# A change to a kernel

A Trainium2 kernel in raw Bass. Each change is traced through the code before it is run; then its result is given, and at the end why.

## The inputs

From the reference program:

~~~python
kernel_name = 'mk_adaln_attn_ffn_d1_seqx_r4_74dc9a'
~~~

The reference program's inputs, by name, type and shape:

~~~text
x: float32 [64, 64, 256]
itok_B_0_15: int32 [64]
itok_B_0_3: int32 [64]
L0_cond_weight: float32 [16, 256, 256]
L0_cond_bias: float32 [16, 256]
L0_attn_Wq: float32 [256, 256]
L0_attn_bq: float32 [256]
L0_attn_Aq: float32 [8, 256]
L0_attn_Bq: float32 [256, 8]
L0_attn_Wk: float32 [256, 256]
L0_attn_bk: float32 [256]
L0_attn_Ak: float32 [8, 256]
L0_attn_Bk: float32 [256, 8]
L0_attn_Wv: float32 [256, 256]
L0_attn_bv: float32 [256]
L0_attn_Av: float32 [8, 256]
L0_attn_Bv: float32 [256, 8]
L0_attn_Wo: float32 [256, 256]
L0_attn_bo: float32 [256]
L0_attn_Ao: float32 [8, 256]
L0_attn_Bo: float32 [256, 8]
L0_attn_rezero: float32 [1]
L0_cond2_lora_A: float32 [4, 16, 256]
L0_cond2_lora_B: float32 [4, 256, 16]
L0_cond2_lang_embed: float32 [4, 256]
L0_ffn_Ws1: float32 [256, 1024]
L0_ffn_bs1: float32 [1024]
L0_ffn_Ws2: float32 [512, 256]
L0_ffn_bs2: float32 [256]
L0_ffn_We1: float32 [12, 256, 1536]
L0_ffn_be1: float32 [12, 1536]
L0_ffn_We2: float32 [12, 768, 256]
L0_ffn_be2: float32 [12, 256]
L0_ffn_Wr: float32 [256, 12]
L0_ffn_br: float32 [12]
~~~

## The kernel

This version passes the check below. Parts that the changes do not touch are left out, as marked.

~~~python
import numpy as np
import concourse.bass as bass
from concourse import mybir
from contextlib import ExitStack
P = 128
B, S, D = 64, 64, 256
H, HD = 16, 16
NCAT, NLANG, RANK, LR = 16, 4, 16, 8
NE, HR, HS = 12, 768, 512
TAU = 1.5
TOK = B * S
NT = TOK // P
KC = D // P
U = 2 * P
# ... lines 15 to 21 stand in the diff
NJ, NJS = HR // 2 // P, HS // 2 // P
CW = 2 * P
UNITS = NE * NJ + NJS
# ... lines 25 to 35 stand in the diff
    f32, bf16, i32, u32 = mybir.dt.float32, mybir.dt.bfloat16, mybir.dt.int32, mybir.dt.uint32
    ALU, ACT, AX = mybir.AluOpType, mybir.ActivationFunctionType, mybir.AxisListType
    ds = bass.ds
    a = args
    out_rows = out
    ctx = ExitStack()
    with ctx:
        def sb(name, shape, dt=f32):
            return ctx.enter_context(nc.sbuf_tensor(name, shape, dt))
# ... lines 45 to 51 stand in the diff
            col[name] = consts[:, at:at + n]
            at += n
        ident = col["ident"]
        w1m = sb("w1_merged", [P, UNITS * CW])
        w1b = sb("w1_bias", [P, UNITS * P], bf16)
        langB = sb("lang_rows", [P, B], bf16)
        lrows = sb("token_rows", [P, NT, TWP])
        ltT = sb("token_rows_T", [P, TOK])
# ... lines 60 to 66 stand in the diff
        bs2_bc = sb("bs2_bc", [P, D])
        ws2 = sb("ws2", [P, HS // P, D])
        sh_x = sb("unit_rows_T", [P, 2, U])
        sh_lang = sb("unit_lang", [P, 2, U // S], bf16)
        arena = sb("arena", [P, SCRATCH + NT * D])
# ... lines 72 to 94 left out
        cond_w = [cut(2, KC, D) for _ in range(2)]
        cT = cut(KC, P)
        qT = cut(KC, P)
        kD = cut(KC, 2, P)
# ... lines 99 to 106 stand in the diff
        x2T = cut(KC, P)
        trow = cut(2, NLANG, RANK)
        lrow = cut(NLANG, NE)
        smax = cut(H)
        rsum = cut(H)
        wm = [cut(KC, D) for _ in range(4)]
# ... lines 113 to 126 left out
        lang_hot = cut(NT, NLANG)
        lang_tmp = cut(B)
        ali_f = cut(ALI)
        ali = cut(ALI // 2).bitcast(bf16)
        ba = sb("ba", [P, KC, NLR + 32])
# ... lines 132 to 140 stand in the diff
        r_n, r_tiles, r_end, r_base, r_one = [cut(NE) for _ in range(5)]
        r_et = cut(NS, NE)
        r_cmp = r_et.rearrange("p t e -> p (t e)")[:, 0:NE * NT].rearrange("p (e t) -> p e t", e=NE)
        r_ef = cut(NS)
        chosen = cut(NT * NE // 2).bitcast(bf16)
        zero_row = be2_bc[:, 0:TWP]
# ... lines 147 to 161 left out
        s_row = [cut(TWP) for _ in range(RING)]
# ... lines 163 to 166 left out
        w1x = [cut(NJ * CW) for _ in range(2)]
        w1bx = [cut(NJ * P // 2) for _ in range(2)]
        gated_be2 = [cut(D) for _ in range(2)]
        cut = Cut(stage)
# ... lines 171 to 177 stand in the diff
        d_be1, d_ws2 = sem("d_be1"), sem("d_ws2")
# ... lines 179 to 185 stand in the diff
         t_ps, t_sb, tT_ps, tT_sb, lg_sb, kept_t, kept_x2) = [sem(n) for n in (
             "c_ps c_ok cT_ps cT_sb xbo_sb xres_sb q_ps q_sb kv_ps k_sb v_sb s_ps max_sb shift_sb "
# ... lines 188 to 194 stand in the diff
        d_add = sem("d_add")
        w1x_ok, w1bx_ok, wide_ok = [sem(f"w1x_ok{j}") for j in range(NJ)], sem("w1bx_ok"), sem("wide_ok")
        (rowT_ps, rowT_sb, h_ps, g_ok, act_ok, gb_ok, y_ps, y_ok) = [sem(n) for n in (
            "rowT_ps", "rowT_sb", "h_ps", "g_ok", "act_ok", "gb_ok", "y_ps", "y_ok")]
        d_out_low, d_out_high, d_dummy = [sem(n) for n in ("d_out_low", "d_out_high", "d_dummy")]
        shx_ok, sh_ps, shg_ok, sha_ok, shy_ps, comb_ok = [sem(n) for n in (
            "shx_ok", "sh_ps", "shg_ok", "sha_ok", "shy_ps", "comb_ok")]
        first_loads = [
# ... lines 203 to 213 stand in the diff
        low_tiles = 2 * overlap[0]
        assert low_tiles * D >= NE * E2 - SCRATCH
        def copy_first(engine, copy, t, s, j):
            e = engine.value_load(expert_of[0:1, ds(t, 1)], min_val=0, max_val=NE - 1)
            copy(w1x[s % 2][:, j * CW:(j + 1) * CW], w1m[:, ds(e * (NJ * CW) + j * CW, CW)]).then_inc(w1x_ok[j], 1)
        n_merge = UNITS
        block = ctx.enter_context(nc.Block())
# ... lines 221 to 250 stand in the diff
            load_be1(0)
            load_tile(2, False)
            load_first(2, first_of(0, 2))
            load_tile(3, True)
            sp.dma_start(ws2[:, :, :].rearrange("p k n -> p (k n)"), a["ws2"]).then_inc(d_ws2, 16)
            for i in range(1, 3):
                load_tile(i + 3, i == 2)
                sp.wait_ge(merge_ps, i)
                load_first(i - 1, first_of(0, i - 1))
            def two_steps(e, more):
                i = 2 * e + 3
                load_tile(i + 3, False)
                sp.wait_ge(l_sum, e + 1)
                load_be1(e + 1)
                if more:
                    for j in (0, 1):
                        sp.wait_ge(merge_ps, 3 * e + (j + 3))
                        load_first(j, first_of(e + 1, j))
                load_tile(i + 4, True)
                if more:
                    sp.wait_ge(merge_ps, 3 * e + 5)
# ... lines 272 to 277 left out
            sp.wait_ge(lg_sb, NT)
            sp.wait_ge(kept_t, NT)
            sp.wait_ge(kept_x2, NT)
            sp.wait_ge(tT_sb, NT)
            def store_out(n, d_out):
                sp.wait_ge(comb_ok, n + 1)
                sp.dma_start(out_rows[ds(n * P, P), :], x2res[:, ds(n * D, D)]).then_inc(d_out, 16)
            def load_second(e):
                sp.dma_start(arena[:, ds(e * E2, E2)], a["we2"][ds(e, 1), :, :].rearrange("o p n -> (o p) n")
                             ).then_inc(d_w2, 16)
# ... lines 288 to 291 left out
            sp.wait_ge(d_out_low, 16 * low_tiles)
            for e in overlap:
                load_second(e)
            with sp.Fori(overlap[0], NT // 2 - 2) as u:
                for v in range(2):
                    store_out(2 * u + v, d_out_high)
            sp.wait_ge(r_done, 1)
            sp.dma_start(be2_bc[:, :], a["L0_ffn_be2"].rearrange("e n -> (e n)").partition_broadcast(P)
# ... lines 300 to 323 stand in the diff
                pool.wait_ge(d_x[s], turn(i, odd))
                if not (isinstance(i, int) and i < 2):
                    pool.wait_ge(x2_sb, i - 1)
                nc.gpsimd.tensor_tensor(x_res[s], x_in[s][:, 0:D], bo_rz, ALU.add).then_inc(xbo_sb, 1)
            def residual_c(i, odd):
                s = int(odd)
                pool.wait_ge(c_ok, i + 1)
                pool.wait_ge(xbo_sb, i + 1)
                nc.gpsimd.tensor_tensor(x_res[s], x_res[s], c_sb, ALU.add).then_inc(xres_sb, 1)
            def keep(i, odd):
                pool.wait_ge(x2_sb, i + 1)
                nc.gpsimd.tensor_tensor(x2res[:, ds(i * D, D)], x2[int(odd)], bs2_bc[:, :], ALU.add).then_inc(kept_x2, 1)
# ... lines 336 to 338 left out
            def cut_bias(g, units, dst):
# ... lines 340 to 342 left out
                nc.gpsimd.tensor_tensor(l_ps[:, 0:n], l_ps[:, 0:n], l_be1[:, 0:n], ALU.add).then_inc(l_sum, 1)
                pool.wait_ge(l_sum, g + 1)
                nc.gpsimd.tensor_tensor(l_high[:, 0:n], l_ps[:, 0:n], col["past_high"].to_broadcast([P, n]),
                                        ALU.mult).then_inc(l_cut, 1)
                pool.wait_ge(l_cut, 4 * g + 1)
                nc.gpsimd.tensor_tensor(l_rest[:, 0:n], l_ps[:, 0:n], l_high[:, 0:n], ALU.subtract).then_inc(l_cut, 1)
                pool.wait_ge(l_cut, 4 * g + 2)
                nc.gpsimd.tensor_tensor(l_mid[:, 0:n], l_rest[:, 0:n], col["past_mid"].to_broadcast([P, n]),
                                        ALU.mult).then_inc(l_cut, 1)
# ... lines 352 to 381 stand in the diff
            with pool.Fori(0, NE) as e:
                tile_steps(2 * e + 3, True)
                tile_steps(2 * e + 4, False)
                cut_bias(e + 1, NJ, w1b[:, ds(e * (NJ * P), NJ * P)])
            for i in range(2 * NE + 3, NT):
# ... lines 387 to 416 stand in the diff
            for t in range(2):
                copy_last(t)
            pool.wait_ge(d_out_low, 16 * low_tiles)
            pool.wait_ge(d_out_high, 16 * (NT - low_tiles))
            for t in range(NS):
                if t + 2 < NS:
                    pool.wait_ge(h_ps, 2 * t + 2)
# ... lines 424 to 434 stand in the diff
                act.wait_ge(merge_ps, n + 1)
                if cut_before is not None:
                    act.wait_ge(l_cut, cut_before)
                copy(w1m[:, ds(at_col, CW)], ps[:, 6, 0:CW])
                copy(l_ps[:, j * P:(j + 1) * P], ps[:, 6, CW:CW + P]).then_inc(merge_sb, 1)
            act.wait_ge(s_sp1, 1)
            copy(wr[0:NLR + NLANG, :], ps[0:NLR + NLANG, 6, 0:NE]).then_inc(s_sp1c, 1)
# ... lines 442 to 451 left out
            def exps(i):
                act.wait_ge(shift_sb, i + 1)
                nc.scalar.activation(probs, probs, ACT.Exp).then_inc(prob_sb, 1)
            def pT_copy(i):
                act.wait_ge(pT_ps, 2 * i + 1)
                copy(probsT[:, 0:4, :].rearrange("p a n -> p (a n)"), ps[:, 0, :]).then_inc(pTa_sb, 1)
# ... lines 458 to 463 left out
            def tT_copy(i):
                act.wait_ge(tT_ps, i + 1)
                copy(ltT[:, ds(i * P, P)], ps[:, 7, 0:P]).then_inc(tT_sb, 1)
# ... lines 467 to 498 left out
            def unit_copy(u, half):
                copy(sh_x[:, half, :], ltT[:, ds(u * U, U)])
                copy(sh_lang[:, half, :], langB[:, ds(u * (U // S), U // S)]).then_inc(shx_ok, 1)
# ... lines 502 to 522 left out
            def widen(t, s, arrived):
                act.wait_ge(d_row[s], arrived)
# ... lines 525 to 528 left out
                copy(s_wide[s % 2][:, P:2 * P].rearrange("p (d n) -> p d n", n=BW),
                     s_row[s][:, NLR:TWP].unsqueeze(1).to_broadcast([P, P // BW, BW])).then_inc(wide_ok, 1)
# ... lines 531 to 543 left out
            act.wait_ge(sh_ps, 2 * (TOK // U))
# ... lines 545 to 553 left out
        def _(dve):
            links = [0]
            def link(ins):
                links[0] += 1
                ins.then_inc(chain, 1)
                dve.wait_ge(chain, links[0])
            V = nc.vector
            dve.wait_ge(d_first, ALL_FIRST)
            V.tensor_copy(ali, ali_f).then_inc(s_const, 1)
            V.tensor_copy(tri_b[:, :], col["tri"]).then_inc(s_const, 1)
            V.tensor_copy(lang_tmp, lang_b[:, :])
            link(V.tensor_copy(lang_f, lang_i[:, :]))
            V.tensor_scalar(langB[:, :], lang_tmp, col["lang_row"], col["one_row"], ALU.is_equal, ALU.add)
            for lang in range(NLANG):
                V.tensor_scalar(lang_hot[:, :, lang], lang_f, float(lang), None, ALU.is_equal)
            dve.wait_ge(s_zero, 3)
            for s in range(2):
                for h in range(2):
                    V.tensor_copy(vD[s][:, :, :, 32 + h],
                                  col["kv"][:, h:h + 1].unsqueeze(2).to_broadcast([P, 2, 8]))
# ... lines 574 to 582 stand in the diff
                if n < 3:
                    ins.then_inc(s_mrgc, 1)
                else:
                    link(ins)
                    V.tensor_scalar(flat, flat, rz, None, ALU.mult).then_inc(s_mrgc, 1)
            def c_add(i, odd):
                s = int(odd)
                dve.wait_ge(c_ps, i + 1)
                dve.wait_ge(d_cb[s], 2 * turn(i, odd))
                if not isinstance(i, int) or i > 0:
                    dve.wait_ge(xres_sb, i)
                V.tensor_tensor(c_sb, ps[:, 5, 0:D], cond_bias[s], ALU.add).then_inc(c_ok, 1)
# ... lines 595 to 612 left out
            def shift(i):
                dve.wait_ge(s_ps, i + 1)
                V.tensor_reduce(smax.rearrange("p (g h) -> p g h", g=4), scores, AX.X, ALU.max).then_inc(max_sb, 1)
# ... lines 616 to 618 left out
                V.tensor_tensor(probs.rearrange("p (g h k) -> p g h k", g=4, k=S), scores,
                                smax.rearrange("p (g h) -> p g h", g=4).unsqueeze(3).to_broadcast([P, 4, 4, S]),
                                ALU.subtract).then_inc(shift_sb, 1)
            def pT_copy(i):
                dve.wait_ge(pT_ps, 2 * i + 2)
                V.tensor_copy(probsT[:, 4:8, :].rearrange("p a n -> p (a n)"), ps[:, 1, :]).then_inc(pTv_sb, 1)
            o_acc = ps[:, 2, 0:8 * 34].rearrange("p (a n) -> p a n", n=34)
            def normalize(i):
# ... lines 627 to 629 left out
                V.tensor_tensor(onorm.rearrange("p (a h d) -> p a h d", h=2, d=HD),
                                o_acc[:, :, 0:32].rearrange("p a (h d) -> p a h d", h=2),
                                rsum.rearrange("p (a h) -> p a h", h=2).unsqueeze(3).to_broadcast([P, 8, 2, HD]),
                                ALU.mult).then_inc(o_sb, 1)
            def x2_add(i, odd):
# ... lines 635 to 639 left out
                V.tensor_tensor(x2[s], ps[:, 7, 0:D], x_res[s], ALU.add).then_inc(x2_sb, 1)
            def lang_routers():
                dve.wait_ge(s_sp1c, 1)
                V.tensor_tensor(r_lang[0:TW, :].rearrange("p (l n) -> p l n", l=NLANG),
                                wr[0:TW, :].unsqueeze(1).to_broadcast([TW, NLANG, NE]),
                                col["block"][0:TW, :].rearrange("p (l n) -> p l n", l=NLANG),
                                ALU.mult).then_inc(r_lang_ok, 1)
            def router_consts():
# ... lines 648 to 651 left out
                V.tensor_scalar(e_bc.rearrange("p l n -> p (l n)"),
                                ps[:, 6, KC * NLANG * NE:(KC + 1) * NLANG * NE], 1.0 / TAU, None,
                                ALU.mult).then_inc(ar_sb, 1)
# ... lines 655 to 660 left out
            def t_mask(i):
# ... lines 662 to 668 left out
                V.tensor_tensor(trow, t_all[:, :, 0:RANK].unsqueeze(1).to_broadcast([P, 2, NLANG, RANK]),
                                hot.unsqueeze(1).unsqueeze(3).to_broadcast([P, 2, NLANG, RANK]), ALU.mult).then_inc(t_sb, 1)
            def logit_sum(i):
                dve.wait_ge(t_sb, i + 1)
                V.tensor_reduce(logits[:, ds(i, 1), :].rearrange("p o n -> p (o n)"),
                                lrow.rearrange("p l n -> p n l"), AX.X, ALU.add).then_inc(lg_sb, 1)
            def tile_steps(i, odd, first=False):
# ... lines 676 to 683 left out
                if not first:
                    t_mask(i - 1)
                normalize(i)
                if two_more:
                    c_add(i + 2, odd)
# ... lines 689 to 697 stand in the diff
            tile_steps(0, False, first=True)
            router_consts()
            tile_steps(1, True)
# ... lines 701 to 719 left out
            def chosen_experts():
                V.tensor_tensor(chosen.rearrange("p (t e) -> p t e", e=NE), r_m1, r_m2, ALU.add).then_inc(r_chosen, 1)
                V.tensor_tensor(r_d, r_max2, r_max1, ALU.subtract).then_inc(r_gap, 1)
            def expert_bases():
# ... lines 724 to 729 left out
                link(V.tensor_tensor_scan(r_end, r_one, r_tiles, 0.0, ALU.mult, ALU.add))
                link(V.tensor_tensor(r_base, r_end, r_tiles, ALU.subtract))
            def slot_bases():
                link(V.scalar_tensor_tensor(out=r_a, in0=r_base.unsqueeze(1).to_broadcast([P, NT, NE]),
                                            scalar=float(P), in1=ps[:, 6, 0:NT * NE].rearrange("p (t e) -> p t e", e=NE),
# ... lines 735 to 743 stand in the diff
                link(V.reciprocal(gate[:, 0, :], r_s))
                V.tensor_tensor(gate[:, 1, :], gate[:, 0, :], r_d, ALU.mult).then_inc(r_gates, 1)
            def tile_experts():
                link(V.tensor_tensor(r_et, r_base.unsqueeze(1).to_broadcast([P, NS, NE]),
                                     col["slot_tile"].unsqueeze(2).to_broadcast([P, NS, NE]), ALU.is_le))
                link(V.tensor_reduce(r_ef, r_et, AX.X, ALU.add))
                V.tensor_scalar(expert_of[:, :], r_ef[0:1, :], -1.0, None, ALU.add).then_inc(r_done, 1)
            def sh_multiply(u, half):
                for hf in range(2):
                    dve.wait_ge(shg_ok, 2 * u + (hf + 1))
                    V.tensor_tensor(sh_aT[half][:, 2 * hf:2 * hf + 2, :].rearrange("p k n -> p (k n)"), ps[:, hf, :],
                                    sh_g[hf], ALU.mult).then_inc(sha_ok, 1)
            def combine(u, v, half):
                n = 2 * u + v
                dve.wait_ge(shy_ps, n + 1)
                V.tensor_tensor(x2res[:, ds(n * D, D)], x2res[:, ds(n * D, D)], ps[:, 4 + v, half * D:(half + 1) * D],
                                ALU.add).then_inc(comb_ok, 1)
# ... lines 761 to 766 left out
            dve.wait_ge(d_zero, 16)
# ... lines 768 to 777 left out
            sh_multiply(2, 0)
            expert_bases()
            slot_bases()
            for v in range(2):
# ... lines 782 to 811 stand in the diff
                V.tensor_copy(s_rowT[s % 2], ps[:, 7, 0:P])
                V.tensor_copy(s_langT[s % 2], ps[:, 7, P:2 * P]).then_inc(rowT_sb, 1)
            def multiply(t, s, hf):
                dve.wait_ge(g_ok, 2 * t + (hf + 1))
                V.tensor_tensor(actT_sb[s % 2][:, hf, :], ps[:, hf, 0:HH], g_sb[hf], ALU.mult).then_inc(act_ok, 1)
            def gate_bias(t, s):
# ... lines 818 to 820 left out
                V.tensor_scalar(gated_be2[s % 2], be2_bc[:, ds(e * D, D)], s_row[s][:, W_COL:W_COL + 1], None,
                                ALU.mult).then_inc(gb_ok, 1)
            def add_bias(t, s):
                dve.wait_ge(y_ps, t + 1)
                dve.wait_ge(gb_ok, t + 1)
                if not (isinstance(t, int) and t < YR):
                    dve.wait_ge(d_add, 16 * t - 16 * (YR - 1))
                V.scalar_tensor_tensor(out=y_sb[s % YR], in0=ps[:, 4 + s % 2, 0:D],
                                       scalar=s_row[s][:, W_COL:W_COL + 1], in1=gated_be2[s % 2],
                                       op0=ALU.mult, op1=ALU.add).then_inc(y_ok, 1)
# ... lines 831 to 843 left out
            dve.wait_ge(sh_ps, 2 * (TOK // U))
# ... lines 845 to 847 left out
            dve.wait_ge(d_be2, 16)
            routed_tiles(0, first=True)
            with dve.Fori(1, NS // RING) as q:
                routed_tiles(q)
            routed_tiles(NS // RING, last=True)
            add_bias(NS - 1, (NS - 1) % RING)
# ... lines 854 to 871 stand in the diff
                for c in range(KC):
                    mm(ps[:, 6, c * n:(c + 1) * n], a_rows[:, c * P:(c + 1) * P], r_lang[0:NLR, :], start=True, stop=True)
                mm(ps[:, 6, KC * n:(KC + 1) * n], ones_f[NLR:TW, :], r_lang[NLR:TW, :], start=True,
                   stop=True).then_inc(ar_ps, 1)
            def condition(i, odd):
                s = int(odd)
                pe.wait_ge(d_x[s], turn(i, odd))
                pe.wait_ge(d_cw[s], 2 * turn(i, odd))
                if not isinstance(i, int) or i > 0:
                    pe.wait_ge(q_sb, i)
                for b in range(2):
                    for k in range(KC):
                        last = mm(ps[b * S:(b + 1) * S, 5, 0:D], xT[s][:, k, b * S:(b + 1) * S],
                                  cond_w[s][:, b, k, :], start=(k == 0), stop=(k == KC - 1))
                last.then_inc(c_ps, 1)
            def c_transpose(i):
                pe.wait_ge(c_ok, i + 1)
# ... lines 889 to 896 stand in the diff
                def transposed(w, bank, at):
                    for m in range(KC):
                        for k in range(KC):
                            last = mm(ps[:, bank, at + m * P:at + (m + 1) * P], wm[w][:, k, m * P:(m + 1) * P], cT[:, k, :],
# ... lines 901 to 906 stand in the diff
                        for k in range(KC):
                            last = mm(ps[h * S:(h + 1) * S, 4, D + b * P:D + (b + 1) * P].rearrange(
# ... lines 909 to 914 stand in the diff
                pe.wait_ge(k_sb, i + 1)
                if not isinstance(i, int) or i > 0:
                    pe.wait_ge(pTa_sb, i)
# ... lines 918 to 987 left out
            def tile_steps(i, odd, first=False, merge_a=None, merge_b=None):
# ... lines 989 to 1005 left out
                if not first:
                    low_rank(i - 1)
                attend(i, odd)
                if not first:
# ... lines 1010 to 1023 stand in the diff
            tile_steps(1, True, merge_b=(0, 0, 16))
            tile_steps(2, False, merge_b=(1, 1, 16))
            with pe.Fori(0, NE) as e:
# ... lines 1027 to 1069 left out
            def ranks():
# ... lines 1071 to 1076 left out
                mm(ps[:, 7, 0:n], ones_b[:, :], chosen, start=True, stop=True).then_inc(r_rank, 1)
            def shared_next(u, half):
                for hf in range(2):
                    hidden(u + 1, 1 - half, hf)
                shared_out(u, half)
            pe.wait_ge(tT_sb, NT)
            pe.wait_ge(d_ws2, 16)
            shared_out(0, 0)
            for hf in range(2):
# ... lines 1086 to 1094 stand in the diff
                pe.wait_ge(wide_ok, t + 1)
                if not isinstance(t, int) or t > 0:
                    pe.wait_ge(rowT_sb, t)
                tr(ps[:, 7, 0:P], s_wide[s % 2][:, 0:P], ident)
                tr(ps[:, 7, P:2 * P], s_wide[s % 2][:, P:2 * P], ident).then_inc(rowT_ps, 1)
            def first_layer(t, s):
# ... lines 1101 to 1104 left out
                for j in range(NJ):
                    at = slice(j * P, (j + 1) * P)
# ... lines 1107 to 1138 left out
            pe.wait_ge(d_w2, 16 * NE)
# ... lines 1140 to 1148 left out
def shape_constants():
    c = np.zeros((P, sum(CONST_COLS.values())), np.float32)
    at, p = 0, np.arange(P)
    cols = {
# ... lines 1153 to 1157 left out
        "slot_tile": np.broadcast_to(np.arange(NS), (P, NS)),
        "block": np.repeat(np.where(p[:, None] < NLR, p[:, None] // RANK == np.arange(NLANG), np.where(
            p[:, None] < NLR + NLANG, p[:, None] - NLR == np.arange(NLANG), p[:, None] == TW - 1)), NE, axis=1),
        "past_high": p[:, None] % 32 // BW >= 1,
# ... lines 1162 to 1167 stand in the diff
        at += n
    ali = np.zeros((P, ALI), np.float32)
    for g in range(4):
        slopes = np.array([0.5 ** (m * 8 + g * 2 + h) for m in range(2) for h in range(2)])
# ... lines 1172 to 1176 left out
def layouts(inputs):
# ... lines 1178 to 1183 left out
    at = {}
    pos = 0
    for name, n in SMALL_COLS.items():
        at[name] = slice(pos, pos + n)
# ... lines 1188 to 1205 left out
    return {
        "x_both": np.concatenate([x, xT], axis=2), "small": small,
        "itok_B_0_15": g["itok_B_0_15"],
        "lang_of": np.repeat(g["itok_B_0_3"].reshape(NT, 2).T, S, axis=0),
# ... lines 1210 to 1217 stand in the diff
        "bo_rows": np.broadcast_to(g["L0_attn_bo"], (P, D)), "bs2_rows": np.broadcast_to(g["L0_ffn_bs2"], (P, D)),
        "be1_rows": be1.reshape(NE + 1, P, NJ * P), "we1": we1, "ws1": ws1,
        "we2": g["L0_ffn_We2"].reshape(NE, HR // P, P, D).transpose(0, 2, 1, 3).reshape(NE, P, -1),
        "ws2": g["L0_ffn_Ws2"].reshape(HS // P, P, D).transpose(1, 0, 2).reshape(P, -1),
# ... lines 1222 to 1239 left out
~~~

## The check

Each version is built for the chip and then run in the instruction-level simulator with its race detector on. The run must end, and the outputs must be finite and agree with the reference within bounds. A version can fail by a data race, a semaphore race, a deadlock, NaN or inf, wrong values, a read of memory that it has not written, or a refusal by the build. The simulator fills memory that was never written with NaN and refuses most reads of bytes that still belong to an earlier tile. The race detector takes semaphore waits and drains, with what follows from them, as order. Queue order serves between TensorE's matmuls and transposes, except in the row-tile case below; on another engine it does not order a compute instruction's write after an earlier compute instruction's read, whatever the distance. It also counts as data races, when nothing orders them, two engines on one PSUM bank and 32-partition quadrant, reads included; two matmuls from different row tiles of one tiling mode into one bank and quadrant; and two Pool instructions in which different Q7 cores both read or both write the same 16 partitions, the cores being counted from each operand's start partition. A wait on an engine's compute instruction covers its earlier compute instructions. Most reads of SBUF or PSUM bytes last written under another tensor's name are refused, padding included.

## Change 1, to the kernel above

~~~diff
--- before.py
+++ after.py
@@ -15,7 +15,7 @@
 NLR = NLANG * RANK
 TW = NLR + NLANG + 1
 TWP = 72
-W_COL, ID_COL = TW, TW + 1
+W_COL = TW
 BW = TWP - NLR
 RN = RANK + NE
 NS = (2 * TOK + NE * (P - 1)) // P
@@ -25,11 +25,15 @@
 HH = NJ * P
 E2 = HR // P * D
 SCRATCH = 14240
+PAIRS, TB = 2 * NT, 4
+BATCHES = PAIRS // TB
+PAD_ROW = 2 * TOK
 RING = 6
 YR = 3
 NEG = -3.0e38
 CONST_COLS = dict(ident=P, tri=P, kmask=2, kv=2, count_down=NE, tile_start=NT, slot_tile=NS,
-                  block=NLANG * NE, past_high=1, past_mid=1, lang_row=1, one_row=1)
+                  block=NLANG * NE, past_high=1, past_mid=1, lang_row=1, one_row=1,
+                  in_tile=P, part_back=1, pad_row=1, id_high=2 * PAIRS)
 SMALL_COLS = dict(wr_raw=KC * NE, bq=KC, bk=KC, rz=1, wr=NE)
 ALI = P + 4 * S
 def adaln_attn_moe(nc, args, out):
@@ -45,7 +49,7 @@
         def sem(name):
             return ctx.enter_context(nc.semaphore(name))
         x2_dram = nc.dram_tensor("x2_dram", [TOK, D], f32).ap()
-        slot_rows = nc.dram_tensor("slot_rows", [NS * P, TWP], f32).ap()
+        gated_rows = nc.dram_tensor("gated_rows", [PAD_ROW + P, TWP], f32).ap()
         consts = sb("consts", [P, sum(CONST_COLS.values())])
         col, at = {}, 0
         for name, n in CONST_COLS.items():
@@ -60,7 +64,15 @@
         logits = sb("logits", [P, NT, NE])
         lgc = sb("logit_consts", [P, NT, NE])
         gate = sb("gate", [P, 2, NT])
-        slot = sb("slot", [P, 2, NT], u32)
+        slot_f = sb("slot", [P, 2, NT])
+        slot_i = sb("slot_int", [P, PAIRS], i32)
+        slot_tile = sb("slot_tile_of", [P, PAIRS])
+        slot_pos = sb("slot_position", [P, PAIRS])
+        hot_tile = sb("hot_tile", [P, TB, NS])
+        hot_pos = [sb(f"hot_position{b}", [P, TB, P], bf16) for b in range(2)]
+        hot_id = [sb(f"hot_id{b}", [P, TB, 2, NS], bf16) for b in range(2)]
+        from_row = sb("from_row", [P, NS], u32)
+        to_row = sb("to_row", [P, NS], u32)
         expert_of = sb("expert_of", [1, NS], i32)
         be2_bc = sb("be2_bc", [P, NE * D])
         stage = sb("stage", [P, NJ * 1024])
@@ -99,8 +111,7 @@
         vD = [cut(2, 8, 34) for _ in range(2)]
         probs = cut(1024)
         probsT = cut(8, P)
-        low_a = probs[0:LR, :].rearrange("p (n d) -> p n d", n=4)
-        low_b = probsT[0:LR, :, :].rearrange("p a n -> p (a n)").rearrange("p (n d) -> p n d", n=4)
+        low = probs[:, 0:2 * D]
         onorm = cut(D)
         oT = cut(KC, P)
         x2 = [cut(D) for _ in range(2)]
@@ -132,9 +143,9 @@
         cat_i = sb("cat_i", [1, B], i32)
         lang_i = sb("lang_i", [P, NT], i32)
         lang_b = sb("lang_b", [P, B], i32)
-        tok_id = sb("tok_id", [P, NT + 1], i32)
         tri_b = sb("tri_b", [P, P], bf16)
         ones_b = sb("ones_b", [P, P], bf16)
+        id_parts = col["id_high"].rearrange("p (n v) -> p n v", v=2)
         cut = Cut(be2_bc)
         r_a, r_b, r_m1, r_m2 = [cut(NT, NE) for _ in range(4)]
         r_max1, r_max2, r_s, r_d = [cut(NT) for _ in range(4)]
@@ -171,7 +182,9 @@
         sh_g = [cut(2 * U) for _ in range(2)]
         sh_aT = [cut(HS // P, U) for _ in range(2)]
         ps = ctx.enter_context(nc.psum_tensor("ps", [P, 8, 512], f32))
-        d_cat, d_first, d_wT, d_zero = [sem(n) for n in ("d_cat", "d_first", "d_wT", "d_zero")]
+        d_cat, d_first, d_low, d_bs2, d_zero = [sem(n) for n in ("d_cat", "d_first", "d_low", "d_bs2", "d_zero")]
+        d_wT = [sem(f"d_wT{c}") for c in "qkvo"]
+        s_ones = sem("s_ones")
         d_x = [sem(f"d_x{s}") for s in range(2)]
         d_cw = [sem(f"d_cw{s}") for s in range(2)]
         d_cb = [sem(f"d_cb{s}") for s in range(2)]
@@ -179,7 +192,7 @@
         s_const, s_hot, s_sp1, s_sp1c, s_mrg, s_mrgc, r_lang_ok, ar_ps, ar_sb = [sem(n) for n in (
             "s_const", "s_hot", "s_sp1", "s_sp1c", "s_mrg", "s_mrgc", "r_lang_ok", "ar_ps", "ar_sb")]
         l_sum, l_cut = sem("l_sum"), sem("l_cut")
-        s_zero, s_id, s_pad = sem("s_zero"), sem("s_id"), sem("s_pad")
+        s_zero, s_row_rest, s_pad = sem("s_zero"), sem("s_row_rest"), sem("s_pad")
         chain = sem("chain")
         (c_ps, c_ok, cT_ps, cT_sb, xbo_sb, xres_sb, q_ps, q_sb, kv_ps, k_sb, v_sb, s_ps, max_sb, shift_sb,
          prob_sb, pT_ps, pTa_sb, pTv_sb, o_ps, rsum_sb, o_sb, oT_ps, oT_sb, att_ps, x2_sb, x2T_ps, x2T_sb,
@@ -188,7 +201,8 @@
              "prob_sb pT_ps pTa_sb pTv_sb o_ps rsum_sb o_sb oT_ps oT_sb att_ps x2_sb x2T_ps x2T_sb "
              "t_ps t_sb tT_ps tT_sb lg_sb kept_t kept_x2").split()]
         d_stage = [sem(f"d_stage{j}") for j in range(NJ)]
-        d_w2, d_be2, d_scatter, gate_col = sem("d_w2"), sem("d_be2"), sem("d_scatter"), sem("gate_col")
+        d_w2, d_be2, d_gated, gate_col = sem("d_w2"), sem("d_be2"), sem("d_gated"), sem("gate_col")
+        tile_hot, ids_hot, ids_ps, ids_sb = sem("tile_hot"), sem("ids_hot"), sem("ids_ps"), sem("ids_sb")
         merge_ps, merge_sb, r_gap, r_exp, r_chosen, r_rank, r_slots, r_gates, r_done = [sem(n) for n in (
             "merge_ps", "merge_sb", "r_gap", "r_exp", "r_chosen", "r_rank", "r_slots", "r_gates", "r_done")]
         d_row = [sem(f"d_row{s}") for s in range(RING)]
@@ -203,11 +217,8 @@
             (consts[:, :], a["consts"]), (small, a["small"]), (ali_f, a["alibi"]),
             (aT.rearrange("p c l n -> p (c l n)"), a["lora_aT"]), (a_rows, a["lora_a"]), (ba[:, :, :].rearrange("p c n -> p (c n)"), a["lora_ba"]),
             (lang_i[:, :], a["lang_of"]), (lang_b[:, :], a["lang_rows"]), (bv_half, a["bv_half"]), (bo_bc, a["bo_rows"])]
-        weight_loads = [
-            (low_a.rearrange("r n d -> r (n d)"), a["low_a"]), (low_b.rearrange("r n d -> r (n d)"), a["low_b"]),
-            (bs2_bc[:, :], a["bs2_rows"])]
-        weight_loads += [(wm[n].rearrange("p c n -> p (c n)"), a["wT"][n]) for n in range(4)]
-        ALL_FIRST, ALL_WEIGHTS = 16 * len(first_loads), 16 * len(weight_loads)
+        ALL_FIRST = 16 * len(first_loads)
+        PROJECTIONS = (1, 2, 0, 3)
         def turn(i, odd):
             return 8 * i + (8 if odd else 16)
         overlap = [e for e in range(NE) if (e + 1) * E2 > SCRATCH]
@@ -221,30 +232,35 @@
         @block.sync
         def _(sp):
             sp.dma_start(cat_i[:, :], a["itok_B_0_15"].unsqueeze(0)).then_inc(d_cat, 16)
-            for dst, src in weight_loads[0:2]:
-                sp.dma_start(dst, src).then_inc(d_wT, 16)
             def load_first(j, src):
                 sp.dma_start(stage_w[j].rearrange("p c r n -> p (c r n)"), src).then_inc(d_stage[j], 16)
             def first_of(e, j):
                 return a["we1"][ds(e, 1), j, :, :].rearrange("o p n -> (o p) n")
-            sp.wait_ge(d_cat, 16)
-            def load_tile(i, odd):
-                s = int(odd)
-                if not (isinstance(i, int) and i < 2):
-                    sp.wait_ge(xbo_sb, i - 1)
-                    sp.wait_ge(c_ok, i - 1)
+            def load_x(i, s):
                 sp.dma_start(x_in[s], a["x_both"][ds(i, 1), :, :].rearrange("o p n -> (o p) n")).then_inc(d_x[s], 16)
+            def load_condition(i, s):
                 for b in range(2):
                     cat = sp.value_load(cat_i[0:1, ds(i * 2 + b, 1)], min_val=0, max_val=NCAT - 1)
                     sp.dma_start(cond_w[s][:, b].rearrange("p c n -> p (c n)"), a["cond_w"][ds(cat, 1), :, :].rearrange(
                         "o p n -> (o p) n")).then_inc(d_cw[s], 16)
                     sp.dma_start(cond_bias[s][b * S:(b + 1) * S, :], a["L0_cond_bias"][ds(cat, 1), :].rearrange(
                         "o n -> (o n)").partition_broadcast(S)).then_inc(d_cb[s], 16)
+            def load_tile(i, odd):
+                if not (isinstance(i, int) and i < 2):
+                    sp.wait_ge(xbo_sb, i - 1)
+                    sp.wait_ge(c_ok, i - 1)
+                load_x(i, int(odd))
+                load_condition(i, int(odd))
             def load_be1(g):
                 sp.dma_start(l_be1, a["be1_rows"][ds(g, 1), :, :].rearrange("o p n -> (o p) n")).then_inc(d_be1, 16)
-            load_tile(0, False)
-            for dst, src in weight_loads[2:]:
-                sp.dma_start(dst, src).then_inc(d_wT, 16)
+            load_x(0, 0)
+            for n in PROJECTIONS[0:2]:
+                sp.dma_start(wm[n].rearrange("p c n -> p (c n)"), a["wT"][n]).then_inc(d_wT[n], 16)
+            sp.wait_ge(d_cat, 16)
+            load_condition(0, 0)
+            for n in PROJECTIONS[2:]:
+                sp.dma_start(wm[n].rearrange("p c n -> p (c n)"), a["wT"][n]).then_inc(d_wT[n], 16)
+            sp.dma_start(bs2_bc[:, :], a["bs2_rows"]).then_inc(d_bs2, 16)
             load_tile(1, True)
             for j in range(NJS):
                 load_first(j, a["ws1"][j])
@@ -300,24 +316,12 @@
                          ).then_inc(d_be2, 16)
             for n in range(NT - 4, NT):
                 store_out(n, d_out_high)
-            def load_rows(t, s):
-                if not (isinstance(t, int) and t < RING):
-                    sp.wait_ge(d_add, 16 * t - 16 * (RING - 1))
-                sp.dma_start(s_row[s], slot_rows[ds(t * P, P), :]).then_inc(d_row[s], 16)
-            sp.wait_ge(d_scatter, 16 * 2 * NT)
-            for s in range(RING):
-                load_rows(s, s)
-            with sp.Fori(1, NS // RING) as q:
-                for s in range(RING):
-                    load_rows(RING * q + s, s)
-            for s in range(NS % RING):
-                load_rows(NS - NS % RING + s, s)
         @block.gpsimd
         def _(pool):
+            nc.gpsimd.memset(ones_b[:, :], 1.0).then_inc(s_ones, 1)
             nc.gpsimd.memset(lrows[:, :, :], 0.0).then_inc(s_zero, 1)
             for s in range(2):
                 nc.gpsimd.memset(vD[s], 0.0).then_inc(s_zero, 1)
-            nc.gpsimd.memset(ones_b[:, :], 1.0).then_inc(s_zero, 1)
             nc.gpsimd.memset(ones_f, 1.0).then_inc(s_zero, 1)
             def residual(i, odd):
                 s = int(odd)
@@ -352,30 +356,23 @@
                 pool.wait_ge(l_cut, 4 * g + 3)
                 nc.gpsimd.tensor_tensor(dst, l_rest[:, 0:n], l_mid[:, 0:n], ALU.subtract).then_inc(l_cut, 1)
             nc.gpsimd.memset(be2_bc[:, 0:TWP + D], 0.0).then_inc(s_pad, 1)
-            nc.gpsimd.iota(tok_id[:, :], pattern=[[P, NT + 1]], base=0, channel_multiplier=1).then_inc(s_id, 1)
             pool.wait_ge(s_zero, 1)
-            pool.wait_ge(s_id, 1)
-            pool.wait_ge(s_pad, 1)
-            nc.gpsimd.tensor_copy(zero_row[:, ID_COL:ID_COL + 1].bitcast(i32), tok_id[:, NT:NT + 1]).then_inc(s_pad, 1)
-            nc.gpsimd.tensor_copy(lrows[:, :, ID_COL:ID_COL + 1].rearrange("p t o -> p (t o)").bitcast(i32),
-                                  tok_id[:, 0:NT]).then_inc(s_id, 1)
-            nc.gpsimd.memset(lrows[:, :, TW - 1:TW], 1.0).then_inc(s_id, 1)
+            nc.gpsimd.memset(lrows[:, :, TW - 1:TW], 1.0).then_inc(s_row_rest, 1)
             pool.wait_ge(s_hot, 1)
-            nc.gpsimd.tensor_copy(lrows[:, :, NLR:NLR + NLANG], lang_hot).then_inc(s_id, 1)
+            nc.gpsimd.tensor_copy(lrows[:, :, NLR:NLR + NLANG], lang_hot).then_inc(s_row_rest, 1)
             residual(0, False)
             residual(1, True)
             residual_c(0, False)
             residual_c(1, True)
-            pool.wait_ge(s_pad, 2)
-            pool.dma_start(slot_rows.rearrange("(t p) n -> p t n", p=P),
-                           zero_row.unsqueeze(1).to_broadcast([P, NS, TWP])).then_inc(d_zero, 16)
+            pool.wait_ge(s_pad, 1)
+            pool.dma_start(gated_rows[PAD_ROW:PAD_ROW + P, :], zero_row).then_inc(d_zero, 16)
             pool.dma_start(out_rows[TOK:TOK + P, :], zero_out).then_inc(d_dummy, 16)
             def tile_steps(i, odd, last=False):
                 if not last:
                     residual(i + 1, not odd)
                     residual_c(i + 1, not odd)
                 keep(i - 1, not odd)
-            pool.wait_ge(d_wT, ALL_WEIGHTS)
+            pool.wait_ge(d_bs2, 16)
             tile_steps(1, True)
             tile_steps(2, False)
             cut_bias(0, NJS, w1b[:, NE * NJ * P:])
@@ -387,30 +384,34 @@
                 tile_steps(i, i % 2 == 1, last=(i == NT - 1))
             keep(NT - 1, True)
             pool.wait_ge(kept_t, NT)
-            pool.wait_ge(s_id, 4)
-            pool.wait_ge(d_zero, 16)
+            pool.wait_ge(s_row_rest, 2)
             pool.wait_ge(r_gates, 1)
             for k in range(2):
-                pool.wait_ge(r_slots, k + 1)
                 nc.gpsimd.tensor_copy(lrows[:, :, W_COL:W_COL + 1].rearrange("p t o -> p (t o)"),
                                       gate[:, k, :]).then_inc(gate_col, 1)
                 pool.wait_ge(gate_col, k + 1)
-                for i in range(NT):
-                    pool.indirect_dma_start(slot_rows, bass.IndirectOffsetOnAxis(slot[:, k, i:i + 1], 0),
-                                            lrows[:, i, :], None).then_inc(d_scatter, 16)
-                pool.wait_ge(d_scatter, 16 * NT * (k + 1))
+                pool.dma_start(gated_rows[k * TOK:(k + 1) * TOK, :].rearrange("(t p) n -> p t n", p=P),
+                               lrows[:, :, :]).then_inc(d_gated, 16)
+                pool.wait_ge(d_gated, 16 * k + 16)
+            def load_rows(t, s):
+                pool.indirect_dma_start(s_row[s], None, gated_rows,
+                                        bass.IndirectOffsetOnAxis(from_row[:, t:t + 1], 0)).then_inc(d_row[s], 16)
             def add_rows(t, s):
                 pool.wait_ge(y_ok, t + 1)
                 if t > 0:
                     pool.wait_ge(d_add, 16 * t)
                 pool.wait_ge(d_dummy, 16)
                 pool.indirect_dma_start(out_rows,
-                                        bass.IndirectOffsetOnAxis(s_row[s][:, ID_COL:ID_COL + 1].bitcast(u32), 0),
+                                        bass.IndirectOffsetOnAxis(to_row[:, t:t + 1], 0),
                                         y_sb[t % YR], None, compute_op=ALU.add).then_inc(d_add, 16)
             def copy_last(t):
                 copy_first(pool, nc.gpsimd.tensor_copy, t, t, 2)
                 e = pool.value_load(expert_of[0:1, ds(t, 1)], min_val=0, max_val=NE - 1)
                 nc.gpsimd.tensor_copy(w1bx[t % 2].bitcast(bf16), w1b[:, ds(e * (NJ * P), NJ * P)]).then_inc(w1bx_ok, 1)
+            pool.wait_ge(d_zero, 16)
+            pool.wait_ge(ids_sb, 2)
+            for s in range(RING):
+                load_rows(s, s)
             pool.wait_ge(r_done, 1)
             pool.wait_ge(sh_ps, 2 * (TOK // U))
             pool.wait_ge(l_cut, 4 * (NE + 1))
@@ -424,11 +425,15 @@
                     copy_last(t + 2)
                 if t > 0:
                     add_rows(t - 1, (t - 1) % RING)
+                    if t - 1 + RING < NS:
+                        load_rows(t - 1 + RING, (t - 1) % RING)
             add_rows(NS - 1, (NS - 1) % RING)
             pool.wait_ge(d_add, 16 * NS)
         @block.scalar
         def _(act):
             copy = nc.scalar.copy
+            for n in range(4):
+                act.dma_start(low[32 * n:32 * n + LR, :], a["low"][n]).then_inc(d_low, 16)
             for dst, src in first_loads:
                 act.dma_start(dst, src).then_inc(d_first, 16)
             def merge_copy(n, j, at_col, cut_before=None):
@@ -574,9 +579,9 @@
             V.tensor_scalar(bq_quarter, bq_col, 0.25, None, ALU.mult)
             V.tensor_scalar(bo_rz, bo_bc, rz, None, ALU.mult).then_inc(s_hot, 1)
             dve.wait_ge(s_hot, 1)
-            def low_rank_weight(n):
-                dve.wait_ge(s_mrg, n + 1)
-                dve.wait_ge(d_wT, ALL_WEIGHTS)
+            def low_rank_weight(at, n):
+                dve.wait_ge(s_mrg, at + 1)
+                dve.wait_ge(d_wT[n], 16)
                 flat = wm[n].rearrange("p c n -> p (c n)")
                 ins = V.scalar_tensor_tensor(out=flat, in0=ps[:, n, :], scalar=1.0 / LR, in1=flat,
                                              op0=ALU.mult, op1=ALU.add)
@@ -689,9 +694,9 @@
                 if not first:
                     logit_sum(i - 1)
             c_add(0, False)
+            for at, n in enumerate(PROJECTIONS):
+                low_rank_weight(at, n)
             lang_routers()
-            for n in range(4):
-                low_rank_weight(n)
             k_spread(0)
             v_spread(0, False)
             c_add(1, True)
@@ -735,9 +740,43 @@
                                             op0=ALU.mult, op1=ALU.add))
             def slots(k, hot):
                 link(V.tensor_tensor(r_b, hot, r_a, ALU.mult))
-                link(V.tensor_reduce(r_s, r_b, AX.X, ALU.add))
-                V.tensor_copy(slot[:, k, :], r_s).then_inc(r_slots, 1)
-                dve.wait_ge(r_slots, k + 1)
+                link(V.tensor_reduce(slot_f[:, k, :], r_b, AX.X, ALU.add))
+            def slot_parts():
+                both = slot_f[:, :, :].rearrange("p k t -> p (k t)")
+                link(V.tensor_copy(slot_i[:, :], both))
+                link(V.tensor_scalar(slot_i[:, :], slot_i[:, :], 7, None, ALU.logical_shift_right))
+                link(V.tensor_copy(slot_tile[:, :], slot_i[:, :]))
+                link(V.scalar_tensor_tensor(out=slot_pos[:, :], in0=slot_tile[:, :], scalar=-float(P), in1=both,
+                                            op0=ALU.mult, op1=ALU.add))
+                link(V.tensor_scalar(id_parts[:, :, 1], slot_pos[:, :], col["part_back"], None, ALU.subtract))
+            def hot_ids(q):
+                at = ds(q * TB, TB)
+                if not isinstance(q, int) or q > 0:
+                    dve.wait_ge(ids_hot, q)
+                V.tensor_tensor(hot_tile[:, :, :], col["slot_tile"].unsqueeze(1).to_broadcast([P, TB, NS]),
+                                slot_tile[:, at].unsqueeze(2).to_broadcast([P, TB, NS]),
+                                ALU.is_equal).then_inc(tile_hot, 1)
+                return at
+            def hot_batch(q, buf):
+                at = hot_ids(q)
+                if not isinstance(q, int) or q > 1:
+                    dve.wait_ge(ids_ps, q - 1)
+                V.tensor_tensor(hot_pos[buf][:, :, :], col["in_tile"].unsqueeze(1).to_broadcast([P, TB, P]),
+                                slot_pos[:, at].unsqueeze(2).to_broadcast([P, TB, P]), ALU.is_equal)
+                dve.wait_ge(tile_hot, q + 1)
+                V.tensor_tensor(hot_id[buf][:, :, :, :],
+                                hot_tile[:, :, :].unsqueeze(2).to_broadcast([P, TB, 2, NS]),
+                                id_parts[:, at, :].unsqueeze(3).to_broadcast([P, TB, 2, NS]),
+                                ALU.mult).then_inc(ids_hot, 1)
+            def row_numbers():
+                dve.wait_ge(ids_ps, BATCHES)
+                high, low_part = ps[:, 6, 0:NS], ps[:, 6, NS:2 * NS]
+                u, v = r_ef, r_et[:, :, 0]
+                link(V.tensor_scalar(u, high, -float(P), col["pad_row"], ALU.mult, ALU.add))
+                link(V.tensor_tensor(u, u, low_part, ALU.subtract))
+                V.tensor_copy(from_row[:, :], u).then_inc(ids_sb, 1)
+                link(V.tensor_scalar(v, u, float(TOK), -float(TOK), ALU.is_ge, ALU.mult))
+                V.tensor_tensor(to_row[:, :], u, v, ALU.add).then_inc(ids_sb, 1)
             def gates():
                 dve.wait_ge(r_exp, 1)
                 link(V.tensor_scalar(r_s, r_d, 1.0, None, ALU.add))
@@ -782,30 +821,36 @@
                 combine(1, v, 1)
             sh_multiply(3, 1)
             slots(0, r_m1)
+            slots(1, r_m2)
             for v in range(2):
                 combine(2, v, 0)
+            slot_parts()
+            sh_multiply(4, 0)
             gates()
-            sh_multiply(4, 0)
-            slots(1, r_m2)
             for v in range(2):
                 combine(3, v, 1)
-            sh_multiply(5, 1)
-            for v in range(2):
-                combine(4, v, 0)
-            tile_experts()
-            sh_multiply(6, 0)
-            for v in range(2):
-                combine(5, v, 1)
-            def shared_two(w, last=False):
+            def shared_two(w, last=False, batch=None):
+                if batch is not None:
+                    hot_batch(batch, 0)
                 sh_multiply(2 * w + 1, 1)
+                if batch is not None:
+                    hot_batch(batch + 1, 1)
                 for v in range(2):
                     combine(2 * w, v, 0)
+                if batch is not None:
+                    hot_batch(batch + 2, 0)
                 if not last:
                     sh_multiply(2 * w + 2, 0)
+                if batch is not None:
+                    hot_batch(batch + 3, 1)
                 for v in range(2):
                     combine(2 * w + 1, v, 1)
-            with dve.Fori(3, TOK // U // 2 - 1) as w:
-                shared_two(w)
+            shared_two(2, batch=0)
+            with dve.Fori(3, 2 + BATCHES // 4) as w:
+                shared_two(w, batch=4 * w - 8)
+            tile_experts()
+            shared_two(2 + BATCHES // 4)
+            row_numbers()
             shared_two(TOK // U // 2 - 1, last=True)
             def rowT_copy(t, s):
                 dve.wait_ge(rowT_ps, t + 1)
@@ -854,18 +899,24 @@
         @block.tensor
         def _(pe):
             mm, tr = nc.tensor.matmul, nc.tensor.transpose
-            def setup_products():
+            def warm(n):
+                for _ in range(n):
+                    mm(ps[:, 7, 0:P], ones_b[:, :], ones_b[:, :], start=True, stop=True)
+            def router_rows():
                 pe.wait_ge(d_first, ALL_FIRST)
                 for c in range(KC):
                     last = mm(ps[0:NLR + NLANG, 6, 0:NE], ba[:, c, 0:NLR + NLANG], wr_raw[:, c, :], start=(c == 0),
                               stop=(c == KC - 1))
                 last.then_inc(s_sp1, 1)
-                pe.wait_ge(d_wT, ALL_WEIGHTS)
-                for n in range(4):
-                    for k in range(KC):
-                        last = mm(ps[:, n, k * D:(k + 1) * D], low_a[:, n, k * P:(k + 1) * P], low_b[:, n, :],
+            def low_rank_products():
+                pe.wait_ge(d_low, 16 * 4)
+                for k in range(KC):
+                    for n in PROJECTIONS:
+                        r = slice(32 * n, 32 * n + LR)
+                        last = mm(ps[:, n, k * D:(k + 1) * D], low[r, k * P:(k + 1) * P], low[r, D:2 * D],
                                   start=True, stop=True)
-                    last.then_inc(s_mrg, 1)
+                        if k == KC - 1:
+                            last.then_inc(s_mrg, 1)
             def router_products():
                 pe.wait_ge(r_lang_ok, 1)
                 n = NLANG * NE
@@ -889,8 +940,10 @@
                 for c in range(KC):
                     last = tr(ps[:, 5, c * P:(c + 1) * P], c_sb[:, c * P:(c + 1) * P], ident)
                 last.then_inc(cT_ps, 1)
-            def project(i):
+            def project(i, first=False):
                 pe.wait_ge(cT_sb, i + 1)
+                if first:
+                    pe.wait_ge(s_mrgc, 1)
                 if not isinstance(i, int) or i > 0:
                     pe.wait_ge(k_sb, i)
                     pe.wait_ge(v_sb, i)
@@ -901,6 +954,8 @@
                                       start=(k == 0), stop=(k == KC - 1))
                     return last
                 transposed(1, 4, 0)
+                if first:
+                    pe.wait_ge(s_mrgc, 2)
                 wv = [wm[2][:, k, :].rearrange("p (h two d) -> p two h d", two=2, d=HD) for k in range(KC)]
                 for b in range(2):
                     for h in range(2):
@@ -909,6 +964,8 @@
                                 "p (h d) -> p h d", d=HD), cT[:, k, b * S:(b + 1) * S], wv[k][:, h],
                                 start=(k == 0), stop=(k == KC - 1))
                 last.then_inc(kv_ps, 1)
+                if first:
+                    pe.wait_ge(s_mrgc, 3)
                 transposed(0, 5, D).then_inc(q_ps, 1)
             def score(i):
                 pe.wait_ge(q_sb, i + 1)
@@ -1010,14 +1067,18 @@
                     row_transpose(i - 1)
                 if two_more:
                     condition(i + 2, odd)
+            pe.wait_ge(s_ones, 1)
+            warm(40)
+            low_rank_products()
+            warm(36)
             condition(0, False)
-            setup_products()
+            router_rows()
             c_transpose(0)
+            project(0, first=True)
+            condition(1, True)
             pe.wait_ge(s_mrgc, 4)
             pe.wait_ge(s_sp1c, 1)
-            pe.wait_ge(s_zero, 5)
-            project(0)
-            condition(1, True)
+            pe.wait_ge(s_zero, 4)
             router_products()
             tile_steps(0, False, first=True)
             pe.wait_ge(ar_sb, 1)
@@ -1086,9 +1147,26 @@
                 hidden(2, 0, hf)
             ranks()
             shared_out(1, 1)
-            with pe.Fori(1, TOK // U // 2 - 1) as w:
-                shared_next(2 * w, 0)
-                shared_next(2 * w + 1, 1)
+            def row_ids(q, buf):
+                pe.wait_ge(ids_hot, q + 1)
+                for j in range(TB):
+                    last = mm(ps[:, 6, 0:2 * NS], hot_pos[buf][:, j, :],
+                              hot_id[buf][:, j, :, :].rearrange("p v t -> p (v t)"),
+                              start=(isinstance(q, int) and q + j == 0),
+                              stop=(isinstance(q, int) and q == BATCHES - 1 and j == TB - 1))
+                last.then_inc(ids_ps, 1)
+            def shared_two(w, batch=None):
+                for half in range(2):
+                    shared_next(2 * w + half, half)
+                    if batch is not None:
+                        for b in range(2):
+                            row_ids(batch + (2 * half + b), b)
+            shared_two(1)
+            shared_two(2, batch=0)
+            with pe.Fori(3, 1 + BATCHES // 4) as w:
+                shared_two(w, batch=4 * w - 8)
+            shared_two(1 + BATCHES // 4, batch=BATCHES - 4)
+            shared_two(2 + BATCHES // 4)
             shared_next(TOK // U - 2, 0)
             shared_out(TOK // U - 1, 1)
             def rows_transpose(t, s):
@@ -1162,6 +1240,10 @@
         "past_mid": p[:, None] % 32 // BW >= 2,
         "lang_row": np.where(p % BW < NLANG, p % BW, -1)[:, None],
         "one_row": (p % BW == NLANG)[:, None],
+        "in_tile": np.broadcast_to(p, (P, P)), "part_back": (p - P)[:, None],
+        "pad_row": (PAD_ROW + p)[:, None],
+        "id_high": np.stack([np.broadcast_to(PAIRS - 1 - np.arange(PAIRS), (P, PAIRS)), np.zeros((P, PAIRS))],
+                            axis=2).reshape(P, -1),
     }
     for name, n in CONST_COLS.items():
         c[:, at:at + n] = cols[name]
@@ -1210,8 +1292,7 @@
         "cond_w": g["L0_cond_weight"].reshape(NCAT, KC, P, D).transpose(0, 2, 1, 3).reshape(NCAT, P, -1),
         "L0_cond_bias": g["L0_cond_bias"],
         "wT": np.stack([by_k(g[f"L0_attn_W{c}"].T) for c in "qkvo"]),
-        "low_a": np.concatenate([g[f"L0_attn_A{c}"] for c in "qkvo"], axis=1),
-        "low_b": np.concatenate([g[f"L0_attn_B{c}"].T for c in "qkvo"], axis=1),
+        "low": np.stack([np.concatenate([g[f"L0_attn_A{c}"], g[f"L0_attn_B{c}"].T], axis=1) for c in "qkvo"]),
         "lora_aT": lora_aT.reshape(P, -1), "lora_a": lora_a, "lora_ba": by_k(ba),
         "lang_rows": np.broadcast_to(g["itok_B_0_3"], (P, B)),
         "bv_half": np.repeat(bv, S, axis=1).reshape(P, P),
~~~

### Trace

**1. Hunks, in order.**
- Constants: ID_COL is dropped. PAIRS=64, TB=4, BATCHES=16, PAD_ROW=8192. Const columns grow by 258.
- DRAM `slot_rows` becomes `gated_rows` [8320, 72].
- SBUF: `slot` is replaced by `slot_f`, `slot_i`, `slot_tile`, `slot_pos`, `hot_tile`, `hot_pos`, `hot_id`, `from_row`, `to_row`.
- `low` lies in `probs[:, 0:512]`. `tok_id` is gone, and `id_parts` views consts.
- Semaphores: `d_wT[4]`, `d_low`, `d_bs2`, `s_ones`, `s_row_rest`, `d_gated`, `tile_hot`, `ids_hot`, `ids_ps`, `ids_sb`.
- SP: load order changes, and the row loads are removed.
- - Pool: memset order, `lrows` fill, three plain stores to `gated_rows`, row gathers, scatter index from `to_row`.
- ACT: four `low` loads.
- DVE: projection order, `slot_parts`, `hot_batch`, `row_numbers`, new interleave.
- PE: `warm` (bank 7), low-rank products (banks 0-3), split `project` waits, `row_ids` (bank 6).
- Layouts: new constants and `low`.

**2. Space.** NS = (8192+1524)//128 = 75. Bytes per partition:
- w1m 38912, w1b 9728, langB 128, lrows 9216, ltT 16384, logits and lgc 3072
- gate and the four slot tensors 1280, hot_tile 1200, hot_pos 2048, hot_id 2400, from/to/expert_of 900
- be2_bc and stage 24576, bs2 1024, ws2 4096, sh_x and sh_lang 2064, arena 89728, ba 768
- small integer and bf16 tensors 1152, consts 689*4 = 2756

The sum is 211432. The Trainium skill's SBUF page leaves about 208 KiB, about 212,800 bytes, so about 1,400 bytes remain, subject to any allocation or padding in lines left out.

**3. Low-rank start.** Could the four row tiles collide in PSUM? Product n reads partitions 32n..32n+7 and writes bank n alone, so the banks differ. `low` is covered by `pe.wait_ge(d_low, 16 * 4)`. `s_mrg` rises in the order k, v, q, o, the same order as DVE's `enumerate(PROJECTIONS)`. The waits `s_mrgc` 1, 2, 3 precede `transposed(1..)`, the `wv` use and `transposed(0..)`. The o weight increments fourth, after its rz scale, and PE waits for 4 before `tile_steps(0)`. Each DVE update waits for its own `d_wT[n]`. The order holds.

**4. Startup cycles.** PE runs condition(0), router_rows, c_transpose(0), project(0). DVE does c_add(0) and then the four weights before `lang_routers`, so PE's waits up to 3 need nothing that PE issues later. `s_zero` now totals 4: lrows, vD twice, ones_f. DVE's 3 still covers both vD memsets. `ones_b` is covered by `s_ones`. Pool's use of bs2_bc has `d_bs2`. No cycle appears.

**5. Rows to DRAM.** Is the second gate column written while the first store still reads lrows? `pool.wait_ge(d_gated, 16 * k + 16)` closes that with 16, and the final value 32 precedes the gathers. The pad rows have `d_zero`. The lang and one columns have `s_row_rest` 2.

**6. Row ids.** For pair index j, high = 63-j and low = position-(p-128), so 8192+p-128*high-low gives 128*j+p for a used slot (8192+p-8064+128j-128-p+p). An unused slot at position m of its tile gives 8192+m. Accumulation in bank 6 starts only at batch 0, j 0. `slot_bases` reads bank 6 on DVE before `ids_hot` 1, so the new writes follow it. Hot buffers: batch q waits `ids_ps >= q-1`, that is, batch q-2 has been consumed. `hot_tile` waits `ids_hot >= q`. PE covers batches 0-3 at w=2, 4-7 at w=3, 8-11 at w=4, and 12-15 at w=5. DVE covers the same batches in w=2 and the loop w=3..5. These counts agree.

**7. Scratch of `row_numbers`.** `u, v = r_ef, r_et[:, :, 0]`. Both were cut after `cut = Cut(be2_bc)`: 1536+128+60 columns precede, then r_et 900 and r_ef 75, ending at 2699 of 3072. So `row_numbers` writes and reads be2_bc. Who else touches be2_bc then? SP runs `sp.wait_ge(r_done, 1)` and then loads `L0_ffn_be2` over all of `be2_bc[:, :]`.

**8. Does the DMA wait for `row_numbers`?** `r_done` is raised by the last instruction of `tile_experts()`. DVE order is: loop w=3,4,5; `tile_experts()`; `shared_two(6)`; `row_numbers()`; `shared_two(7, last=True)`. Thus `r_done` comes a whole unit pair before `row_numbers`. Formerly `tile_experts` was the last user printed.

SP also waits on `comb_ok` before that point. `overlap[0]` is 9 ((9+1)*1536 = 15360 > 14240, while 9*1536 = 13824 is not). `Fori(9, 14)` stores tiles 18 to 27, and its last wait is `comb_ok >= 28`. DVE's combine of n=27 comes from unit 13, v=1, inside `shared_two(6)`, and raises comb_ok to 28 before `row_numbers`. SP needs only that and `r_done`. Tiles 28-31 are stored after the be2 DMA. The DMA statement waits on neither `ids_ps` nor `ids_sb`.

**9. First conflicting pair.** After comb_ok=28, DVE waits `ids_ps >= 16` and writes `u` from bank 6, then reads it, then writes `v`. SP may at the same time finish store 27 and start the be2 load into those columns. No increment from `row_numbers` reaches SP, and none from the DMA reaches DVE before its `dve.wait_ge(d_be2, 16)`, which comes later in the program. The accesses are unordered in both directions. The load could also replace the computed row numbers with bias values.

**10. Remaining place.** The gathers moved from after SP's comb_ok waits to before Pool's `sh_ps` wait. They write `s_row`, whose region is set in lines left out. No verdict is drawn from that.

**11. Weighing.** The startup, gate-store and bank 6 orders close. The be2_bc reuse does not: both waits ahead of the load are met before `row_numbers` begins, on every schedule, so the missing order is structural. The forecast is a reported data race between the be2 DMA and DVE's `row_numbers`; wrong indices would be only its consequence.

Verdict before the run: it fails with a data race (chance of passing: 6 in 100).

### Result

The version failed with a data race.

~~~text
RaceCondition: Single-core race (core 0)
WRITE(be2_bc) without proper synchronization with prior op READ(be2_bc) which is DVE instruction #621, but this WRITE is only synchronized with DVE instructions through #617. The current op is SDMA packets on HWDGE queue of SP (qSPDynamicHW) engines 0,1,2,3,4,5,6,7,8,9,10,11,12,13,14,15 (#258 on engine 0).
Prior Instruction I-5858 : DVE TensorScalarPtr out=[dt.float32@be2_bc_set+1724:[[3072, 128], [12, 75]]] in=[dt.float32@be2_bc_set+2624:[[3072, 128], [1, 75]], 4096, -4096] op0=AluOpType.is_ge reverse0=False op1=AluOpType.mult reverse1=False apply_transpose=False is_tensor_scalar_addr=False is_scalar_tensor_tensor=False is_tensor_tensor_scan=False negate_second_output=False  update:S[chain]++1
Current Instruction I-749 :  SP DMACopy wait:S[r_done]>=1 out=[dt.float32@be2_bc_set:[[3072, 128], [1, 3072]]] in=[dt.float32@in_L0_ffn_be2_dram_set:[[0, 128], [1, 3072]]] queue=qSPDynamicHW mode=Copy oob_is_err=True cce_op=AluOpType.bypass single_packet=False ant_dge_precooked=True  update:S[d_be2]+=16
~~~

## Trying a fix

Steps 7 to 9 found this: DVE #621 is the `is_ge` line of `row_numbers`, reading `u` at be2_bc column 2624, while I-749 waits `r_done` and is ordered only through #617. The load needs both `ids_sb` increments, the second following the last scratch read.

~~~diff
--- before.py
+++ after.py
@@ -313,4 +313,5 @@
                     store_out(2 * u + v, d_out_high)
             sp.wait_ge(r_done, 1)
+            sp.wait_ge(ids_sb, 2)
             sp.dma_start(be2_bc[:, :], a["L0_ffn_be2"].rearrange("e n -> (e n)").partition_broadcast(P)
                          ).then_inc(d_be2, 16)
~~~

The second `ids_sb` increment sits on the final reader of `u` and `v`, so it covers all DVE scratch use before the load. `row_numbers` needs PE's sixteen batches but nothing SP issues after this wait, and DVE awaits `d_be2` only later, so no cycle appears. The remaining risk is the earlier gathers: `s_row` likely shares space with shared-unit data, and the first fault ended the run before they could be judged. Chance of passing: 72 in 100.

The patched version passed the check.

The run confirms that with `sp.wait_ge(ids_sb, 2)` the be2 load has its order and no deadlock follows; the `s_row` doubt, a guess at left-out lines, met no fault, and the patched version was not run on a chip. The patch cures the fault. It gives up the overlap of the load with `row_numbers`. Issuing the load after the last four stores would also order it, through `comb_ok`, but later.

## Why change 1 failed

The rule is in the message: a write must be ordered after an earlier read of the same bytes. The code shows the missing wait. Before the change `tile_experts` was the last printed user of this scratch, so `r_done` covered it.

The Trainium skill's overview calls unsynced concurrent access to the same memory a real hazard. A chip could compute row numbers from bias values, or leave row numbers inside the bias table (not run).

The trace in hindsight. Steps 7 to 9 decided the case, and they hold: the place of the scratch, `r_done` raised too early, and `comb_ok` 28 raised before `row_numbers`. The patched version settles within the check what steps 3 to 6 closed and the `s_row` doubt of step 10, which rested on left-out lines; step 2's total had the same limit. No second fault showed. Step 6 lets p stand for two partitions: in `8192+p` it must be the slot's position, and in `low` it is the token's own partition. Its result 128*j+p holds.

To carry over. When a change adds a late user of scratch that a DMA or another engine later overwrites, check that some wait ahead of that write, directly or through a chain of waits, covers the new last use and not only the former one.
